# A change to a kernel

A Trainium2 kernel in raw Bass. Each change is traced through the code before it is run; then its result is given, and at the end why.

## The inputs

From the reference program:

~~~python
kernel_name = 'mk_gnn_resnorm_d2_gnn_r32_1b0e1d'
~~~

The reference program's inputs, by name, type and shape:

~~~text
x: float32 [3125, 128]
src: int32 [53125]
dst: int32 [53125]
edge_type_3: int32 [53125]
edge_weight: float32 [53125]
L0_gnn_W_self1: float32 [128, 150]
L0_gnn_W_neigh1: float32 [128, 150]
L0_gnn_b1: float32 [150]
L0_gnn_W_self2: float32 [150, 128]
L0_gnn_W_neigh2: float32 [150, 128]
L0_gnn_b2: float32 [128]
L1_gnn_W: float32 [3, 128, 128]
L1_gnn_gamma: float32 [128]
L1_gnn_beta: float32 [128]
L1_gnn_running_mean: float32 [128]
L1_gnn_running_var: float32 [128]
~~~

## The kernel

This version passes the check below. Parts that the changes do not touch are left out, as marked.

~~~python
# ... lines 1 to 4 stand in the diff
F16 = mybir.dt.float16
BF16 = mybir.dt.bfloat16
I32 = mybir.dt.int32
ALU = mybir.AluOpType
ACT = mybir.ActivationFunctionType
AX = mybir.AxisListType
P = 125
SLOTS = 5
BANK = 512
# ... lines 14 to 20 stand in the diff
BUILD_BANKS = 3
LAG = 2
RANKS = 128
X_LIMIT, WEIGHT_LIMIT, BIAS_LIMIT, EDGE_LIMIT = 32.0, 0.2, 16.0, 500.0
LOW = 2048.0
def gnn_block(nc, x, edges, ew, w_self1, w_neigh1, b1, w_self2, w_neigh2, b2,
# ... lines 27 to 29 left out
    N, F = x.shape
    H = w_self1.shape[1]
    R = w_rel.shape[0]
    LISTS = edges.shape[0]
    GATHERED, HIGH, LOWER, FULL, DENSE = (k * BANK for k in (3, 4, 5, 6, 7))
    TILES, CHUNKS = N // P, E // P
    H2 = H - F
    TRIPS = CHUNKS // SLOTS
    DTRIPS = TILES // SLOTS
# ... lines 39 to 41 left out
    COLS = TILES * J
    KEYS = TILES + 1
    BUCKETS = KEYS * TILES
    HALF = BUCKETS // 2
# ... lines 46 to 48 left out
    FIELDS = 4
    SLOT_WORDS = (P * KEYS + TILES * FIELDS * KEYS) // 2
# ... lines 51 to 55 left out
    with ExitStack() as ctx:
        def sb(name, shape, dt=F32):
            return ctx.enter_context(nc.sbuf_tensor(name, shape, dt))
        def sem(name):
            return ctx.enter_context(nc.semaphore(name))
        def sems(name, n=SLOTS):
            return [sem(f"{name}{k}") for k in range(n)]
# ... lines 63 to 67 left out
                def cut(shape, dt=F32):
                    n = 1
                    for d in shape[1:]:
                        n *= d
                    words = -(-n * mybir.dt.size(dt) // 4)
                    assert at[0] + words <= size // 4, (name, shape)
                    ap = whole[0:shape[0], at[0]:at[0] + words]
                    at[0] += words
                    if dt != F32:
                        ap = ap.bitcast(dt)
                    ap = ap[:, 0:n]
                    if len(shape) == 3:
                        ap = ap.rearrange("p (a b) -> p a b", b=shape[2])
                    if len(shape) == 4:
                        ap = ap.rearrange("p (a b c) -> p a b c", b=shape[2], c=shape[3])
                    return ap
# ... lines 84 to 90 left out
        ps = ctx.enter_context(nc.psum_tensor("ps", [128, 8 * BANK], F32))
        acc = ps
        DEG = BANKS * BANK
        x_sb = sb("x_sb", [P, TILES, F])
        w1s = sb("w1s", [F, H])
        w1n = sb("w1n", [F, H])
# ... lines 97 to 108 left out
        flag_f = sb("flag_f", [1, 5])
# ... lines 110 to 115 left out
        slots = region("slots", 11704)
        adj = big()([P, TILES, TILES * P], BF16)
        xhl = features()([P, TILES, XW], F16)
        ghl = pairs()([P, TILES, 2 * F], F16)
        cut = big()
# ... lines 121 to 124 left out
        win_w = cut([P, TILES, J])
        bucket = cut([P, KEYS, COLS], F16)
        before = cut([P, KEYS, COLS], F16)
# ... lines 128 to 130 left out
        values = cut([P, FIELDS, COLS], F16)
        record = cut([P, SLOTS, FIELDS * KEYS * JP], F16)
        lower = cut([P, P], F16)
        ident_h = cut([P, P], F16)
        ones_h = cut([P, P], F16)
        ones_f = cut([P, 1])
        outside_h = cut([128, 16], F16)
        ones_all = cut([128, 1], F16)
        flag_row = cut([1, 2, HALF])
        outside = cut([128, 16])
        src_n, dst_n, src_hi, src_lo, dst_hi, dst_lo, tile_of, is_in, is_self, typ_n, is_r1 = (
            cut([P, COLS]) for _ in range(11))
        rel_row = cut([P, COLS], I32)
        cut = pairs()
        src_hot = [cut([RANKS, P * w], BF16) for w in SPLIT]
        dst_hot = [cut([RANKS, P * w], BF16) for w in SPLIT]
        cut = slots()
# ... lines 148 to 152 left out
        is_out = pairs()([128, TILES * F])
        cut = slots()
        row_x = cut([128, SLOTS, F])
        row_m = cut([128, SLOTS, F])
        cols = cut([F, SLOTS, 2 * 128])
        low = cut([P, 2, F])
        ones_r = sb("ones_r", [RANKS, 1], BF16)
        cut = features()
        y_slot = cut([P, SLOTS, R * F])
# ... lines 162 to 182 stand in the diff
        place_typ = [None, cut([RANKS, TILES, KEYS], F16), cut([RANKS, TILES, KEYS], F16)]
        hots = [cut([RANKS, 5, P * w], F16) for w in SPLIT]
        x1_self = cut([P, 2, F])
        a02 = cut([P, RING, 2 * P], F16)
        a1 = cut([P, RING, P])
        sum_high = cut([F, 2 * P])
        dense_sums = cut([F, 3, P])
        cut = big()
# ... lines 191 to 199 left out
        cut = slots()
# ... lines 201 to 203 left out
        cut = features()
        g_g_sb = cut([P, TILES, F])
        cut = pairs()
# ... lines 207 to 215 left out
        cut = big(2 * TILES * F + 12 * CHUNKS + N + P + SLOTS * (1 + F))
        g_y_sb = cut([P, TILES, R * F])
        g_lo_hot = cut([P, SLOTS, P])
# ... lines 219 to 225 stand in the diff
        starts_counted = sem("starts_counted")
        limits_checked, limits_summed = sem("limits_checked"), sem("limits_summed")
# ... lines 228 to 233 stand in the diff
        numbers_ready = sem("numbers_ready")
        ranks_parts = sem("ranks_parts")
        ranks_summed = sem("ranks_summed")
# ... lines 237 to 240 left out
        hots_ready = sems("hots_ready", 2)
# ... lines 242 to 247 left out
        pairs_ready = sem("pairs_ready")
# ... lines 249 to 262 left out
        sums2_ready = sem("sums2_ready")
# ... lines 264 to 266 left out
        x1_kept = sem("x1_kept")
# ... lines 268 to 271 left out
        y_stored = sems("y_stored")
        place_made = sem("place_made")
        idx_ready = sem("idx_ready")
        landed = sems("landed")
# ... lines 276 to 282 stand in the diff
        block_kept = sem("block_kept")
        block_used = sem("block_used")
        self_copied = sem("self_copied")
        sums_copied = sem("sums_copied")
        sums_joined = sem("sums_joined")
# ... lines 288 to 290 left out
        slots_saved = sem("slots_saved")
        bn_root = sem("bn_root")
# ... lines 293 to 295 left out
        out_stored = sems("out_stored")
        conv_step, self_step, conv2_step, norm_step = (sem(n) for n in ("conv_step", "self_step", "conv2_step", "norm_step"))
# ... lines 298 to 339 left out
        def nth(trip, k):
            return trip * SLOTS + (k + 1 - SLOTS)
        def one(t):
            return bass.ds(t, 1)
        def conv_bank(k, a=0, b=BANK):
            return bank(k + 1, a, b)
        def pipeline(eng, step):
            def trip(i, first=False, last=False):
                for k in range(SLOTS + (DEPTH if last else 0)):
                    back = lambda d, k=k: (i * SLOTS + (k - d), (k - d) % SLOTS, i + (k - d) // SLOTS)
                    has = lambda d, k=k: (not first or k - d >= 0) and (not last or k - d < SLOTS)
# ... lines 351 to 357 left out
        def window_loads(eng, queue, first, end):
            eng.wait_ge(starts_ready, 1)
            with eng.Fori(first, end) as t:
                start = eng.value_load(start_i[0:1, one(t)], min_val=0, max_val=E - WINDOW)
                eng.dma_start(win[:, :, bass.ds(t * J, J)],
                              edges[:, bass.ds(start, WINDOW)].rearrange("a (p j) -> p a j", j=J)).then_inc(WIN_IN[queue], 16)
        @block.sync
# ... lines 365 to 371 stand in the diff
            sp.dma_start(w2[:, F:2 * F], w_self2[0:F, :]).then_inc(W_IN, 16)
            sp.dma_start(w2t[:, 0:F], w_neigh2[F:H, :]).then_inc(W_IN, 16)
# ... lines 374 to 379 left out
            with sp.If(fits):
                sp.wait_ge(numbers_ready, 1)
                sp.dma_start(rows_dram, rel_row).then_inc(rows_saved, 16)
                sp.dma_start(scales_dram[:, 0:COLS], dst_lo).then_inc(rows_saved, 16)
                sp.dma_start(scales_dram[:, COLS:2 * COLS], src_n).then_inc(rows_saved, 16)
                sp.wait_ge(sorted_kept, nth(DTRIPS + 1, SLOTS - 1))
                sp.wait_ge(ident_made, 4)
                sp.dma_start(slots_dram, slots_saved_part).then_inc(slots_saved, 16)
# ... lines 388 to 407 stand in the diff
                    sp.dma_start(nodes[:, bass.ds(q * 2, 2), :], result[:, bass.ds(q * 2, 2), :]).then_inc(out_stored[0], 16)
                sp.wait_ge(out_ready, TILES)
                sp.dma_start(nodes[:, TILES - 1, :], result[:, TILES - 1, :]).then_inc(out_stored[0], 16)
                sp.wait_ge(out_stored[0], 16 * (PAIRS + 1))
            with sp.Else():
# ... lines 413 to 430 left out
                sp.dma_start(out.rearrange("(t p) f -> p t f", p=P), x_sb[:]).then_inc(any_out_stored, 16)
                sp.wait_ge(any_out_stored, 16)
        @block.gpsimd
        def _(pool):
# ... lines 435 to 446 left out
            iota(tile_of.rearrange("p (t j) -> p t j", j=J), [[1, TILES], [0, J]]).then_inc(consts, 1)
            pool.wait_ge(consts, 2)
            nc.gpsimd.affine_select(out=ident[:], in_=ident[:], compare_op=ALU.not_equal, fill=1.0, base=0,
                                    pattern=[[-1, 128]], channel_multiplier=1)
            nc.gpsimd.affine_select(out=ident_h, in_=ident_h, compare_op=ALU.not_equal, fill=1.0, base=0,
# ... lines 452 to 458 stand in the diff
                               ew[bass.ds(start, WINDOW)].rearrange("(p j) -> p j", j=J)).then_inc(WINW_IN, 16)
            iota(rank_iota, [[1, RANKS], [0, JP]]).then_inc(ident_made, 1)
# ... lines 461 to 464 left out
            with pool.If(fits):
                for k in range(SLOTS):
                    pool.wait_ge(sums2_ready, nth(DTRIPS, k))
                iota(place_f, [[1, P]], base=1).then_inc(place_made, 1)
                for k in range(SLOTS):
                    pool.wait_ge(y_stored[k], 16 * DTRIPS)
                def gather(q, u, fresh):
# ... lines 472 to 474 left out
                    pool.sem_inc(issued, 1)
# ... lines 476 to 484 left out
            with pool.Else():
# ... lines 486 to 488 left out
                for layer, table in enumerate((x, g_table, y_table)):
                    if layer == 1:
                        for k in range(SLOTS):
                            pool.wait_ge(any_g_stored[k], 16 * DTRIPS)
                    if layer == 2:
                        for k in range(SLOTS):
                            pool.wait_ge(any_y_stored[k], 16 * DTRIPS)
                    with pool.Fori(layer * TRIPS, (layer + 1) * TRIPS) as i:
                        for k in range(SLOTS):
                            pool.wait_ge(any_idx_ready, nth(i + 1, k))
                            pool.wait_ge(any_chunk_done, nth(i + 1, k))
                            pool.sem_inc(any_issued, 1)
# ... lines 501 to 503 left out
        @block.scalar
        def _(act):
# ... lines 506 to 512 stand in the diff
                copy = lambda o, a: nc.scalar.activation(o, a, ACT.Copy)
                for k in range(SLOTS):
                    act.sem_inc(sorted_kept, 1)
                    act.sem_inc(y_kept, 1)
                act.sem_inc(blocks_kept, GROUPS)
                act.sem_inc(self_kept, 1)
                with act.Fori(0, DTRIPS) as i:
                    for k in range(SLOTS):
                        act.wait_ge(sorted_out, nth(i + 2, k))
                        copy(buckets[:, one(i * SLOTS + k), :],
                             ps[:, k * BANK:k * BANK + FIELDS * KEYS].rearrange("p (a f) -> p a f", a=1)).then_inc(sorted_kept, 1)
                act.wait_ge(rows_saved, 48)
                with act.Fori(0, TILES) as t:
                    for g in range(GROUPS):
                        n = min(4, TILES - 4 * g)
                        act.wait_ge(blocks_ready, t * GROUPS + g + 1)
                        copy(adj[:, one(t), 4 * g * P:(4 * g + n) * P],
                             ps[0:P, g * BANK:g * BANK + n * P].rearrange("p (a f) -> p a f", a=1)).then_inc(blocks_kept, 1)
                    act.wait_ge(self_ready, t + 2)
                    copy(self_count[:, one(t)], ps[0:P, 7 * BANK:7 * BANK + 1]).then_inc(self_kept, 1)
                act.wait_ge(W_IN, 16 * 9)
                act.wait_ge(slots_saved, 16)
                def first_conv(back, has):
                    if has(0):
                        t, k, _ = back(0)
                        act.wait_ge(g_ready, t + 1)
                        copy(row_x[0:P, k, :], x_sb[:, one(t), :].rearrange("p a f -> p (a f)")).then_inc(row_ready, 1)
                    if has(1):
                        t, k, _ = back(1)
# ... lines 542 to 544 left out
                    if has(2):
                        t, k, _ = back(2)
# ... lines 547 to 550 left out
                    if has(3):
                        t, k, _ = back(3)
# ... lines 553 to 557 left out
                copy(wrT, ps[:, 7 * BANK:7 * BANK + R * F]).then_inc(wr_kept, 1)
                def second_conv(back, has):
                    if has(0):
                        t, k, _ = back(0)
                        act.wait_ge(var2_ready, t + 1)
                        nc.scalar.activation(rstd[:, k:k + 1], mv[:, k, 1:2], ACT.Sqrt, bias=eps[0:P, :]).then_inc(root2_ready, 1)
# ... lines 564 to 570 stand in the diff
                        t, k, i = back(3)
                        act.wait_ge(y_ready, t + (SLOTS + 1))
                        if not isinstance(i, int) or i > 0:
                            act.wait_ge(y_stored[k], 16 * i)
                        copy(y_slot[:, k, :], conv_bank(k, 0, R * F)[0:P, :]).then_inc(y_kept, 1)
                pipeline(act, second_conv)
                act.wait_ge(L1_IN, 16 * 3)
                def feed(q, u, fresh):
                    if not fresh:
                        act.wait_ge(tile_done, q - 1)
# ... lines 581 to 589 stand in the diff
                    act.wait_ge(block_used, q * KEYS + KEYS)
                    if not fresh:
                        act.wait_ge(dense_done, q)
                    copy(sum_high, ps[:, HIGH:HIGH + 2 * P])
                    nc.scalar.activation(dense_sums[:, 2, :], ps[:, FULL:FULL + P], ACT.Copy, scale=1.0 / WEIGHT_SCALE).then_inc(sums_copied, 1)
# ... lines 595 to 597 left out
                def keep_blocks(q, u, first=False, last=False):
# ... lines 599 to 602 left out
                    copy(x1_self[:, u, :], x_sb[:, one(q * 2), :].rearrange("p a f -> p (a f)")).then_inc(self_copied, 1)
                    for b in range(KEYS):
                        act.wait_ge(block_built, q * KEYS + b + 1)
                        if not (first and b < RING):
                            act.wait_ge(block_used, q * KEYS + previous_use(b, RING))
# ... lines 608 to 610 left out
                        copy(a1[:, at, :], ps[0:P, o + 2 * P:o + 3 * P]).then_inc(block_kept, 1)
# ... lines 612 to 625 left out
            with act.Else():
# ... lines 627 to 659 left out
                with act.Fori(0, DTRIPS) as i:
# ... lines 661 to 663 left out
                    for k in range(SLOTS):
                        act.wait_ge(any_turned1, nth(i + 2, k))
                        nc.scalar.copy(g_cols[:, k, 0, 0:P], acc[:, k * BANK:k * BANK + P]).then_inc(any_cols1_ready, 1)
# ... lines 667 to 674 left out
        def _(dve):
            V = nc.vector
            steps = [0]
            def step(instruction):
                steps[0] += 1
                instruction.then_inc(dve_step, 1)
                dve.wait_ge(dve_step, steps[0])
            dve.wait_ge(DST_IN, 16)
            step(V.memset(before_lim, 0.0))
            for t in range(1, TILES):
                step(V.tensor_scalar(below, dst_all, float(t * P), None, ALU.is_lt, ALU.add,
                                     accum_out=before_lim[:, t:t + 1]))
            V.memset(rank, 0.0).then_inc(starts_counted, 1)
            dve.wait_ge(starts_summed, 1)
            V.tensor_scalar(start_i[:], ps[0:1, 7 * BANK:7 * BANK + TILES], float(E - WINDOW), None,
                            ALU.min).then_inc(starts_ready, 1)
            dve.wait_ge(high_ready, 1)
# ... lines 692 to 699 stand in the diff
            step(V.tensor_copy(dst_lo, win[:, 1, :]))
            step(V.tensor_copy(src_lo, win[:, 3, :]))
            step(V.tensor_tensor(src_lo, src_lo, dst_lo, ALU.not_equal))
            step(V.tensor_tensor(is_self, src_n, dst_lo, ALU.is_equal))
            step(V.tensor_tensor(is_self, is_self, src_lo, ALU.mult))
            for node, hi in ((src_n, src_hi), (dst_lo, dst_hi)):
# ... lines 706 to 710 left out
            step(V.scalar_tensor_tensor(out=dst_lo, in0=dst_hi, scalar=-float(P), in1=dst_lo, op0=ALU.mult, op1=ALU.add))
            step(V.tensor_scalar(dst_n, src_hi, -1.0, float(TILES), ALU.mult, ALU.add))
            step(V.tensor_tensor(dst_n, dst_n, is_self, ALU.mult))
            step(V.tensor_tensor(dst_n, dst_n, src_hi, ALU.add))
            step(V.scalar_tensor_tensor(out=dst_n, in0=dst_n, scalar=1.0, in1=is_in, op0=ALU.add, op1=ALU.mult))
            for b in range(KEYS):
                mark = V.tensor_scalar(bucket[:, b, :], dst_n, float(b + 1), None, ALU.is_equal)
# ... lines 718 to 739 stand in the diff
            V.tensor_scalar(flag_f[0:1, 2:3], flag_f[0:1, 0:1], float(RANKS), None, ALU.is_le)
            step(V.tensor_scalar(flag_f[0:1, 3:4], flag_f[0:1, 1:2], float(E), None, ALU.is_equal))
            step(V.tensor_tensor(flag_f[0:1, 3:4], flag_f[0:1, 3:4], flag_f[0:1, 4:5], ALU.mult))
            V.tensor_tensor(flag_i[:], flag_f[0:1, 2:3], flag_f[0:1, 3:4], ALU.mult).then_inc(flag_ready, 1)
            dve.wait_ge(flag_ready, 1)
            fits = dve.value_load(flag_i[0:1, 0:1], min_val=0, max_val=1)
# ... lines 746 to 775 stand in the diff
                with dve.Fori(0, DTRIPS) as i:
                    for k in range(SLOTS):
                        dve.wait_ge(sorted_out, nth(i + 1, k))
                        V.tensor_tensor(rank_hot[:, k, :].rearrange("p (r j) -> p r j", j=JP), rank_iota,
                                        rank[:, one(i * SLOTS + k), :].broadcast_to([P, RANKS, JP]),
                                        ALU.is_equal)
                        here = bass.ds((i * SLOTS + k) * J, J)
# ... lines 783 to 788 left out
                dve.wait_ge(pairs_ready, 1)
                for k in range(SLOTS):
                    dve.wait_ge(sorted_kept, nth(DTRIPS + 1, k))
                dve.wait_ge(slots_saved, 16)
# ... lines 793 to 826 left out
                def self_part(t, k):
# ... lines 828 to 836 left out
                    V.tensor_tensor(low[:, k % 2, :], g,
                                    ghl[:, one(t), 0:F].rearrange("p a f -> p (a f)"), ALU.subtract).then_inc(bank_free, 1)
# ... lines 839 to 841 left out
                def first_conv(back, has):
                    if has(1):
                        mean(*back(1)[0:2])
                    if has(4):
                        self_part(*back(4)[0:2])
# ... lines 847 to 849 left out
                def second_conv(back, has):
                    if has(0):
                        t, k, _ = back(0)
                        s = t * 4
                        xt = x_sb[:, one(t), :].rearrange("p a f -> p (a f)")
                        dve.wait_ge(sums2_ready, t + 1)
                        V.tensor_scalar(low[:, k % 2, :], conv_bank(k, F, 2 * F)[0:P, :], deg_inv[:, one(t)],
                                        1.0 / LOW, ALU.mult, ALU.mult).then_inc(conv2_step, 1)
                        dve.wait_ge(conv2_step, s + 1)
                        V.scalar_tensor_tensor(out=low[:, k % 2, :], in0=conv_bank(k, 0, F)[0:P, :],
                                               scalar=deg_inv[:, one(t)], in1=low[:, k % 2, :],
                                               op0=ALU.mult, op1=ALU.add).then_inc(conv2_step, 1)
                        dve.wait_ge(conv2_step, s + 2)
                        V.tensor_tensor(row_m[0:P, k, :], low[:, k % 2, :], xt, ALU.add).then_inc(conv2_step, 1)
# ... lines 864 to 866 left out
                        dve.sem_inc(wait_taken, 1)
                        V.bn_aggr(mv[:, k, :], stats[:, k, :]).then_inc(var2_ready, 1)
                    if has(1):
                        t, k, _ = back(1)
                        dve.wait_ge(root2_ready, t + 1)
                        V.reciprocal(rstd[:, k:k + 1], rstd[:, k:k + 1]).then_inc(root_inv, 1)
                        dve.wait_ge(root_inv, t + 1)
# ... lines 874 to 879 stand in the diff
                for r in (1, 2):
                    step(V.tensor_scalar(place_typ[r], dst_typ, -float(r * TYPE_STEP), None, ALU.add))
                def one_hots(q, h, fresh=False):
                    w, at = SPLIT[h], h * SPLIT[0]
                    if not fresh:
                        dve.wait_ge(block_built, q * KEYS + (at + w - KEYS))
                    t = one(q * 2)
                    hot = lambda v: hots[h][:, v, :].rearrange("p (n b) -> p n b", b=w)
                    col = lambda f: records[:, t, f * KEYS + at:f * KEYS + at + w].broadcast_to([RANKS, P, w])
                    typ = lambda r: place_typ[r][:, t, at:at + w].broadcast_to([RANKS, P, w])
                    V.tensor_tensor(hot(4), places[h], typ(1), ALU.is_equal).then_inc(hot1_step, 1)
                    V.tensor_tensor(hot(0), places[h], col(0), ALU.is_equal)
                    V.tensor_tensor(hot(1), places[h], col(1), ALU.is_equal)
                    V.tensor_tensor(hot(2), places[h], typ(2), ALU.is_equal)
                    dve.wait_ge(hot1_step, q * 4 + (2 * h + 1))
# ... lines 895 to 915 stand in the diff
                    for j in range(J):
                        c = (q * 2 + 1) * J + j
# ... lines 918 to 923 stand in the diff
                    xt = x_sb[:, one(t), :].rearrange("p a f -> p (a f)")
                    z = z_t[:, kind, :]
# ... lines 926 to 928 left out
                    V.tensor_tensor(z, ps[0:P, o:o + F], xt, ALU.add).then_inc(read, 1)
                    dve.wait_ge(read, q + 1)
                    V.tensor_tensor(z, z, bn_a, ALU.mult).then_inc(norm_step, 1)
                    dve.wait_ge(norm_step, s + 1)
                    V.tensor_tensor(z, z, bn_b, ALU.add).then_inc(norm_step, 1)
# ... lines 934 to 938 left out
                    dve.sem_inc(wait_taken, 1)
                    V.bn_aggr(mv[:, kind, :], stats[:, kind, :]).then_inc(var3_ready, 1)
                def norm_out(q, kinds=2):
                    dve.wait_ge(root3_ready, q + 1)
                    V.reciprocal(rstd[:, 0:kinds], rstd[:, 0:kinds]).then_inc(root_inv3, 1)
                    dve.wait_ge(root_inv3, q + 1)
                    for kind in range(kinds):
                        V.tensor_scalar(result[:, one(q * 2 + kind), :].rearrange("p a f -> p (a f)"), z_t[:, kind, :],
                                        mv[:, kind, 0:1], rstd[:, kind:kind + 1],
                                        ALU.subtract, ALU.mult).then_inc(out_ready, 1)
                def pair(q, u, last=False):
                    join_sums(q - 1)
                    norm_in(q - 1, 1)
                    one_hots(q, 1)
                    norm_in(q - 1, 0)
                    if not last:
                        destinations(q, u, isinstance(q, int) and q < 2)
# ... lines 956 to 963 stand in the diff
                        pair(i * 2 - u, u)
                pair(PAIRS - 1, 1)
                pair(PAIRS, 0, last=True)
                join_sums(PAIRS)
                norm_in(PAIRS, 0, alone=True)
                norm_out(PAIRS, 1)
            with dve.Else():
                dve.wait_ge(WINW_IN, 16 * TILES)
                steps = [0]
                def step(instruction):
                    steps[0] += 1
                    instruction.then_inc(any_dve_step, 1)
                    dve.wait_ge(any_dve_step, steps[0])
                flat = "p t f -> p (t f)"
                for k in range(SLOTS):
                    dve.sem_inc(any_g_kept, 1)
# ... lines 980 to 1063 left out
                V.tensor_tensor(g_bn_b[:], g_bn[:, 1, :], g_bn_b[:], ALU.subtract).then_inc(any_x1_ready, 1)
                dve.wait_ge(any_x1_ready, 1)
                for k in range(SLOTS):
                    dve.wait_ge(any_y_stored[k], 16 * DTRIPS)
# ... lines 1068 to 1077 left out
        def _(pe):
            mm = nc.tensor.matmul
            pe.wait_ge(starts_counted, 1)
            pe.wait_ge(consts, 1)
            mm(ps[0:1, 7 * BANK:7 * BANK + TILES], ones_f, before_lim, start=True, stop=True).then_inc(starts_summed, 1)
            pe.wait_ge(buckets_marked, 1)
            pe.wait_ge(ident_made, 1)
# ... lines 1085 to 1099 stand in the diff
                for k in range(SLOTS):
                    for credit in (sorted_out, g_ready, y_ready):
# ... lines 1102 to 1111 stand in the diff
                        pe.wait_ge(sorted_kept, nth(i + 1, k))
                        hot = rank_hot[:, k, :].rearrange("p (r j) -> p r j", j=JP)
                        fields = record[:, k, :].rearrange("p (g j) -> p g j", j=JP)
                        for j in range(J):
                            last = mm(bank(k, 0, FIELDS * KEYS), hot[:, :, j], fields[:, :, j],
                                      start=(j == 0), stop=(j == J - 1))
                        last.then_inc(sorted_out, 1)
                for k in range(SLOTS):
                    pe.wait_ge(sorted_kept, nth(DTRIPS + 1, k))
                with pe.Fori(0, TILES) as t:
                    for h, w in enumerate(SPLIT):
# ... lines 1123 to 1125 left out
                        for b in range(w):
# ... lines 1127 to 1135 left out
                            last = mm(ps[0:P, g * BANK + n * P:g * BANK + (n + 1) * P], s_hot[:, :, b], d_hot[:, :, b],
# ... lines 1137 to 1143 left out
                def first_conv(back, has):
                    if has(0):
                        t, k, _ = back(0)
                        pe.wait_ge(bank_free, t + 1)
                        for b in range(TILES):
                            last = mm(conv_bank(k, 0, 2 * F + 1)[0:P, :],
# ... lines 1150 to 1152 left out
                    if has(1):
                        t, k, _ = back(1)
# ... lines 1155 to 1158 left out
                    if has(2):
                        t, k, _ = back(2)
# ... lines 1161 to 1167 left out
                    if has(3):
                        t, k, _ = back(3)
# ... lines 1170 to 1182 left out
                def second_conv(back, has):
                    if has(0):
                        t, k, _ = back(0)
                        pe.wait_ge(y_kept, t + 1)
                        for b in range(TILES):
                            last = mm(conv_bank(k, 0, 2 * F)[0:P, :],
# ... lines 1189 to 1191 left out
                    if has(2):
                        t, k, _ = back(2)
                        pe.wait_ge(x1_ready, t + 1)
                        nc.tensor.transpose(conv_bank(k, 384, 384 + P), row_x[0:P, k, :], ident[0:P, 0:P]).then_inc(turned2, 1)
                    if has(3):
                        t, k, _ = back(3)
# ... lines 1198 to 1203 left out
                def dense_out(q):
# ... lines 1205 to 1208 left out
                    for n, r in enumerate((0, 2, 1)):
                        last = mm(ps[0:P, DENSE:DENSE + F], dense_sums[:, n, :], wrT[:, r * F:(r + 1) * F],
# ... lines 1211 to 1224 left out
                def use(q, b, u):
                    pe.wait_ge(block_kept, q * KEYS + b + 1)
                    at = b % RING
                    first, last = b == 0, b == KEYS - 1
# ... lines 1229 to 1235 left out
                    mm(ps[:, FULL:FULL + P], x1_self[:, u, :] if last else x_sb[:, b, :], a1[:, at, :],
                       start=first, stop=last).then_inc(block_used, 1)
                def dense(q, u, first=False):
                    for b in range(KEYS + LAG):
                        if b < KEYS:
                            build(q, b, first)
                        if b == LAG and not first:
                            pe.wait_ge(sums_joined, q)
                            pe.wait_ge(sums_copied, q)
# ... lines 1245 to 1248 left out
                def gathered(q, u, i, first=False):
                    pe.wait_ge(dst_ready, q + 1)
                    if not first:
                        pe.wait_ge(acc_read, q)
                    pe.wait_ge(landed[u], (i + 1) * (16 * J))
                    for j in range(J):
# ... lines 1255 to 1261 stand in the diff
                    for u in (1, 0):
                        dense(i * 2 - u, u)
                        gathered(i * 2 - u, u, i - u)
# ... lines 1265 to 1268 left out
            with pe.Else():
                mm = nc.tensor.matmul
# ... lines 1271 to 1273 left out
                for k in range(SLOTS):
                    for credit in (any_chunk_done, any_deg_used, any_turned, any_turned1):
                        pe.sem_inc(credit, 1)
# ... lines 1277 to 1286 left out
                def aggregate(layer):
                    for b in range(BANKS):
                        clear(b)
                    with pe.Fori(layer * TRIPS, (layer + 1) * TRIPS) as i:
                        for k in range(SLOTS):
                            pe.wait_ge(any_landed[k], 16 * i + 16)
                            pe.wait_ge(any_onehot_ready, nth(i + 1, k))
                            for t in range(TILES):
                                last = mm(acc[0:P, t * F:(t + 1) * F], g_onehot[:, k, t * P:(t + 1) * P], g_feat[:, k, :],
# ... lines 1296 to 1360 left out
~~~

## The check

Each version is built for the chip and then run in the instruction-level simulator with its race detector on. The run must end, and the outputs must be finite and agree with the reference within bounds. A version can fail by a data race, a semaphore race, a deadlock, NaN or inf, wrong values, a read of memory that it has not written, or a refusal by the build. The simulator fills memory that was never written with NaN and refuses most reads of bytes that still belong to an earlier tile.

## Change 1, to the kernel above

~~~diff
--- before.py
+++ after.py
@@ -1,4 +1,5 @@
 from contextlib import ExitStack
+import numpy as np
 import concourse.bass as bass
 from concourse import mybir
 F32 = mybir.dt.float32
@@ -14,7 +15,7 @@
 ROUND = 12582912.0
 J = 19
 JP = 20
-EARLY = 14
+WINDOW_SHARES = (9, 18)
 DEPTH = 4
 TYPE_STEP = 128
 WEIGHT_SCALE = 64.0
@@ -162,21 +163,21 @@
         wr = cut([F, R * F])
         wrT = cut([F, R * F])
         cut = big()
-        x1hl = ghl
+        x1hl = cut([P, TILES, 2 * F], F16)
         rows_in = cut([P, COLS], I32)
         scales_in = cut([P, 2 * COLS])
+        slots_in = cut([RANKS, SLOT_WORDS])
+        bn = cut([P, 4, F])
+        FREED = -(-(TILES * F + 3 * COLS + SLOT_WORDS + 4 * F) * 4 // (N * 2))
+        bn_s = cut([P, F])
+        bn_a = cut([P, F])
+        bn_b = cut([P, F])
         idx_t = cut([P, 2, J], I32)
         feat_t = cut([P, 2, J * F])
         dst_t = cut([P, 2, J * P])
         place_f = cut([P, P])
-        bn = cut([P, 4, F])
-        bn_s = cut([P, F])
-        bn_a = cut([P, F])
-        bn_b = cut([P, F])
         z_t = cut([P, 2, F])
         result = cut([P, TILES, F])
-        x1_low = result.rearrange("p t f -> p (t f)")
-        slots_in = cut([RANKS, SLOT_WORDS])
         places = [slots_in[:, a * P // 2:(a + w) * P // 2].bitcast(F16).rearrange("p (n b) -> p n b", b=w)
                   for a, w in ((0, SPLIT[0]), (SPLIT[0], SPLIT[1]))]
         records = slots_in[:, KEYS * P // 2:SLOT_WORDS].bitcast(F16).rearrange("p (t g) -> p t g", g=FIELDS * KEYS)
@@ -219,7 +220,7 @@
         any_hT = cut([F, SLOTS, P])
         any_hTt = cut([H2, SLOTS, P])
         DST_IN, X_IN, W_IN, WINW_IN = (sem(n) for n in ("DST_IN", "X_IN", "W_IN", "WINW_IN"))
-        WIN_IN = sems("WIN_IN", 2)
+        WIN_IN = sems("WIN_IN", 3)
         consts = sem("consts")
         ident_made = sem("ident_made")
         dve_step = sem("dve_step")
@@ -228,6 +229,7 @@
         starts_summed = sem("starts_summed")
         starts_ready = sem("starts_ready")
         buckets_marked = sem("buckets_marked")
+        prefixes_counted = sem("prefixes_counted")
         buckets_counted = sem("buckets_counted")
         flag_ready = sem("flag_ready")
         rows_saved = sem("rows_saved")
@@ -276,7 +278,7 @@
         issued = sem("issued")
         dst_ready = sem("dst_ready")
         tile_done = sem("tile_done")
-        x1_high = sem("x1_high")
+        low_step = sem("low_step")
         x1_pairs = sem("x1_pairs")
         hots_made = sems("hots_made", 2)
         block_built = sem("block_built")
@@ -365,7 +367,7 @@
         def _(sp):
             sp.dma_start(dst_all, dst.rearrange("(p c) -> p c", p=P)).then_inc(DST_IN, 16)
             sp.dma_start(x_sb[:], x.rearrange("(t p) f -> p t f", p=P)).then_inc(X_IN, 16)
-            window_loads(sp, 0, 0, EARLY)
+            window_loads(sp, 0, 0, WINDOW_SHARES[0])
             sp.dma_start(w1s[:], w_self1).then_inc(W_IN, 16)
             sp.dma_start(w1n[:], w_neigh1).then_inc(W_IN, 16)
             sp.dma_start(w2[:, 0:F], w_neigh2[0:F, :]).then_inc(W_IN, 16)
@@ -388,20 +390,24 @@
                 for k in range(SLOTS):
                     sp.wait_ge(sums_ready, nth(DTRIPS, k))
                 sp.dma_start(wr.rearrange("o (r i) -> o r i", r=R), w_rel.rearrange("r o i -> o r i")).then_inc(WR_IN, 16)
-                with sp.Fori(0, DTRIPS) as i:
+                def store_rows(i):
                     for k in range(SLOTS):
                         sp.wait_ge(y_kept, nth(i + 2, k))
                         sp.dma_start(
                             y_table.rearrange("(r n) f -> n r f", r=R)[bass.ds((i * SLOTS + k) * P, P), :, :],
                             y_slot[:, k, :].rearrange("p (r f) -> p r f", r=R)).then_inc(y_stored[k], 16)
-                for k in range(SLOTS):
-                    sp.wait_ge(sums2_ready, nth(DTRIPS, k))
+                with sp.Fori(0, DTRIPS - 2) as i:
+                    store_rows(i)
+                sp.wait_ge(sums2_ready, FREED)
                 sp.wait_ge(rows_saved, 48)
+                sp.wait_ge(slots_saved, 16)
                 sp.dma_start(rows_in, rows_dram).then_inc(L1_IN, 16)
                 sp.dma_start(scales_in, scales_dram).then_inc(L1_IN, 16)
                 sp.dma_start(slots_in, slots_dram).then_inc(L1_IN, 16)
                 for k, v in enumerate((gamma, beta, run_mean, run_var)):
                     sp.dma_start(bn[:, k, :], v.rearrange("(a f) -> a f", a=1).partition_broadcast(P)).then_inc(BN_IN, 16)
+                for i in (DTRIPS - 2, DTRIPS - 1):
+                    store_rows(i)
                 nodes = out.rearrange("(t p) f -> p t f", p=P)
                 with sp.Fori(0, PAIRS) as q:
                     sp.wait_ge(out_ready, q * 2 + 2)
@@ -452,7 +458,7 @@
                                     pattern=[[-1, P]], channel_multiplier=1)
             nc.gpsimd.affine_select(out=lower, in_=lower, compare_op=ALU.is_gt, fill=0.0, base=0,
                                     pattern=[[1, P]], channel_multiplier=-1).then_inc(ident_made, 1)
-            pool.wait_ge(starts_ready, 1)
+            window_loads(pool, 2, WINDOW_SHARES[1], TILES)
             with pool.Fori(0, TILES) as t:
                 start = pool.value_load(start_i[0:1, one(t)], min_val=0, max_val=E - WINDOW)
                 pool.dma_start(win_w[:, one(t), :].rearrange("p a j -> p (a j)"),
@@ -506,7 +512,7 @@
             act.wait_ge(X_IN, 16)
             act.wait_ge(consts, 1)
             nc.scalar.activation(xhl[:, :, 0:F], x_sb[:], ACT.Copy).then_inc(high_ready, 1)
-            window_loads(act, 1, EARLY, TILES)
+            window_loads(act, 1, WINDOW_SHARES[0], WINDOW_SHARES[1])
             act.wait_ge(flag_ready, 1)
             fits = act.value_load(flag_i[0:1, 0:1], min_val=0, max_val=1)
             with act.If(fits):
@@ -564,7 +570,8 @@
                     if has(2):
                         t, k, _ = back(2)
                         act.wait_ge(x1_ready, t + 1)
-                        copy(x_sb[:, one(t), :].rearrange("p a f -> p (a f)"), row_x[0:P, k, :]).then_inc(x1_kept, 1)
+                        copy(x_sb[:, one(t), :].rearrange("p a f -> p (a f)"), row_x[0:P, k, :])
+                        copy(x1hl[:, one(t), 0:F].rearrange("p a f -> p (a f)"), row_x[0:P, k, :]).then_inc(x1_kept, 1)
                         act.wait_ge(turned2, t + 1)
                         copy(cols[:, k, 0:P], conv_bank(k, 384, 384 + P)).then_inc(cols2_ready, 1)
                     if has(3):
@@ -581,9 +588,6 @@
                     copy(idx_t[:, u, :], rows_in[:, bass.ds((q * 2 + 1) * J, J)]).then_inc(idx_ready, 1)
                 for q in range(2):
                     feed(q, q, True)
-                for k in range(SLOTS):
-                    act.wait_ge(x1_kept, nth(DTRIPS, k))
-                copy(x1hl[:, :, 0:F], x_sb[:]).then_inc(x1_high, 1)
                 act.wait_ge(BN_IN, 16 * 4)
                 nc.scalar.activation(bn_s, bn[:, 3, :], ACT.Sqrt, bias=eps[0:P, :]).then_inc(bn_root, 1)
                 def copy_sums(q, fresh):
@@ -692,8 +696,17 @@
             xl = x_low.rearrange("p (t f) -> p t f", f=F)
             step(V.tensor_tensor(xl, x_sb[:], xhl[:, :, 0:F], ALU.subtract))
             V.tensor_scalar(xhl[:, :, F:2 * F], xl, LOW, None, ALU.mult).then_inc(pairs_ready, 1)
-            dve.wait_ge(WIN_IN[0], 16 * EARLY)
-            dve.wait_ge(WIN_IN[1], 16 * (TILES - EARLY))
+            def count_outside(c, checks, limit):
+                n, width = checks.shape
+                step(V.tensor_scalar(is_out[0:n, 0:width], checks, limit, None, ALU.is_gt, ALU.add,
+                                     accum_out=outside[0:n, 2 * c:2 * c + 1]))
+                step(V.tensor_scalar(is_out[0:n, 0:width], checks, -limit, None, ALU.is_lt, ALU.add,
+                                     accum_out=outside[0:n, 2 * c + 1:2 * c + 2]))
+            dve.wait_ge(pairs_ready, 1)
+            step(V.memset(outside, 0.0))
+            count_outside(0, x_sb[:].rearrange("p t f -> p (t f)"), X_LIMIT)
+            for queue, tiles in enumerate(np.diff((0, *WINDOW_SHARES, TILES)).tolist()):
+                dve.wait_ge(WIN_IN[queue], 16 * tiles)
             dve.wait_ge(consts, 2)
             V.tensor_copy(src_n, win[:, 0, :])
             V.tensor_copy(typ_n, win[:, 2, :])
@@ -718,22 +731,41 @@
             mark.then_inc(buckets_marked, 1)
             dve.wait_ge(W_IN, 16 * 9)
             dve.wait_ge(WINW_IN, 16 * TILES)
-            dve.wait_ge(pairs_ready, 1)
-            step(V.memset(outside, 0.0))
-            checked = ((x_sb[:].rearrange("p t f -> p (t f)"), X_LIMIT), (w1s[:], WEIGHT_LIMIT), (w1n[:], WEIGHT_LIMIT),
+            checked = ((w1s[:], WEIGHT_LIMIT), (w1n[:], WEIGHT_LIMIT),
                        (w2[:], WEIGHT_LIMIT), (w2t[:], WEIGHT_LIMIT), (b1a[:], BIAS_LIMIT), (b1b[:], BIAS_LIMIT),
                        (win_w.rearrange("p t j -> p (t j)"), EDGE_LIMIT))
             for c, (checks, limit) in enumerate(checked):
-                n, width = checks.shape
-                step(V.tensor_scalar(is_out[0:n, 0:width], checks, limit, None, ALU.is_gt, ALU.add,
-                                     accum_out=outside[0:n, 2 * c:2 * c + 1]))
-                step(V.tensor_scalar(is_out[0:n, 0:width], checks, -limit, None, ALU.is_lt, ALU.add,
-                                     accum_out=outside[0:n, 2 * c + 1:2 * c + 2]))
+                count_outside(c + 1, checks, limit)
             V.tensor_copy(outside_h, outside).then_inc(limits_checked, 1)
+            marks = bucket.rearrange("p b (t j) -> p (b t) j", j=J)
+            ahead = before.rearrange("p b (t j) -> p (b t) j", j=J)
+            dve.wait_ge(prefixes_counted, 1)
+            for h in range(2):
+                step(V.tensor_copy(ahead[:, h * HALF:(h + 1) * HALF, 0:1],
+                                   ps[0:P, (2 + h) * BANK:(2 + h) * BANK + HALF].rearrange("p (c a) -> p c a", a=1)))
+            for j in range(1, J):
+                step(V.tensor_tensor(ahead[:, :, j], ahead[:, :, j - 1], marks[:, :, j - 1], ALU.add))
+            V.tensor_tensor(before, before, bucket, ALU.mult).then_inc(ranks_parts, 1)
+            dve.wait_ge(WINW_IN, 16 * TILES)
+            V.scalar_tensor_tensor(out=rel_row, in0=typ_n, scalar=float(N), in1=src_n, op0=ALU.mult, op1=ALU.add)
+            V.tensor_scalar(is_r1, typ_n, 1.0, None, ALU.is_equal)
+            step(V.scalar_tensor_tensor(out=dst_lo, in0=dst_lo, scalar=1.0, in1=is_in, op0=ALU.add, op1=ALU.mult))
+            step(V.tensor_scalar(src_n, win_w.rearrange("p t j -> p (t j)"), 1.0, 0.5, ALU.add, ALU.mult))
+            V.tensor_tensor(src_n, src_n, is_r1, ALU.mult).then_inc(dve_step, 1)
+            steps[0] += 1
+            step(V.tensor_scalar(is_r1, is_r1, -1.0, 1.0, ALU.mult, ALU.add))
+            V.tensor_tensor(src_n, src_n, is_r1, ALU.add).then_inc(numbers_ready, 1)
+            dve.wait_ge(numbers_ready, 1)
+            V.tensor_scalar(values[:, 0, :], src_lo, 1.0, None, ALU.add)
+            V.scalar_tensor_tensor(out=values[:, 1, :], in0=typ_n, scalar=float(TYPE_STEP), in1=dst_lo,
+                                   op0=ALU.mult, op1=ALU.add)
+            step(V.tensor_scalar(values[:, 2, :], src_n, WEIGHT_SCALE, None, ALU.mult))
+            step(V.scalar_tensor_tensor(out=values[:, 3, :], in0=src_n, scalar=WEIGHT_SCALE, in1=values[:, 2, :],
+                                        op0=ALU.mult, op1=ALU.subtract))
             dve.wait_ge(buckets_counted, 1)
             step(V.tensor_copy(flag_row, ps[0:1, 0:2 * BANK].rearrange("p (b c) -> p b c", b=2)[:, :, 0:HALF]))
             dve.wait_ge(limits_summed, 1)
-            step(V.tensor_reduce(flag_f[0:1, 4:5], ps[0:1, 7 * BANK:7 * BANK + 16], AX.X, ALU.add))
+            step(V.tensor_reduce(flag_f[0:1, 4:5], ps[0:1, 4 * BANK:4 * BANK + 16], AX.X, ALU.add))
             V.tensor_scalar(flag_f[0:1, 4:5], flag_f[0:1, 4:5], 0.5, None, ALU.is_lt)
             V.tensor_reduce(flag_f[0:1, 0:1], flag_row, AX.XY, ALU.max)
             step(V.tensor_reduce(flag_f[0:1, 1:2], flag_row, AX.XY, ALU.add))
@@ -746,30 +778,6 @@
             with dve.If(fits):
                 for k in range(SLOTS):
                     dve.sem_inc(bank_free, 1)
-                dve.wait_ge(WINW_IN, 16 * TILES)
-                V.scalar_tensor_tensor(out=rel_row, in0=typ_n, scalar=float(N), in1=src_n, op0=ALU.mult, op1=ALU.add)
-                V.tensor_scalar(is_r1, typ_n, 1.0, None, ALU.is_equal)
-                step(V.scalar_tensor_tensor(out=dst_lo, in0=dst_lo, scalar=1.0, in1=is_in, op0=ALU.add, op1=ALU.mult))
-                step(V.tensor_scalar(src_n, win_w.rearrange("p t j -> p (t j)"), 1.0, 0.5, ALU.add, ALU.mult))
-                V.tensor_tensor(src_n, src_n, is_r1, ALU.mult).then_inc(dve_step, 1)
-                steps[0] += 1
-                step(V.tensor_scalar(is_r1, is_r1, -1.0, 1.0, ALU.mult, ALU.add))
-                V.tensor_tensor(src_n, src_n, is_r1, ALU.add).then_inc(numbers_ready, 1)
-                dve.wait_ge(numbers_ready, 1)
-                V.tensor_scalar(values[:, 0, :], src_lo, 1.0, None, ALU.add)
-                V.scalar_tensor_tensor(out=values[:, 1, :], in0=typ_n, scalar=float(TYPE_STEP), in1=dst_lo,
-                                       op0=ALU.mult, op1=ALU.add)
-                step(V.tensor_scalar(values[:, 2, :], src_n, WEIGHT_SCALE, None, ALU.mult))
-                step(V.scalar_tensor_tensor(out=values[:, 3, :], in0=src_n, scalar=WEIGHT_SCALE, in1=values[:, 2, :],
-                                            op0=ALU.mult, op1=ALU.subtract))
-                marks = bucket.rearrange("p b (t j) -> p (b t) j", j=J)
-                ahead = before.rearrange("p b (t j) -> p (b t) j", j=J)
-                for h in range(2):
-                    step(V.tensor_copy(ahead[:, h * HALF:(h + 1) * HALF, 0:1],
-                                       ps[0:P, (2 + h) * BANK:(2 + h) * BANK + HALF].rearrange("p (c a) -> p c a", a=1)))
-                for j in range(1, J):
-                    step(V.tensor_tensor(ahead[:, :, j], ahead[:, :, j - 1], marks[:, :, j - 1], ALU.add))
-                V.tensor_tensor(before, before, bucket, ALU.mult).then_inc(ranks_parts, 1)
                 dve.wait_ge(ranks_summed, 1)
                 step(V.tensor_copy(rank[:, :, 0:J], ps[0:P, 7 * BANK:7 * BANK + COLS].rearrange("p (t j) -> p t j", j=J)))
                 dve.wait_ge(ident_made, 2)
@@ -874,6 +882,14 @@
                         dve.wait_ge(y_ready, t + 1)
                         V.tensor_scalar(row_x[0:P, k, :], row_m[0:P, k, :], mv[:, k, 0:1], rstd[:, k:k + 1],
                                         ALU.subtract, ALU.mult).then_inc(x1_ready, 1)
+                    if has(3):
+                        t, k, _ = back(3)
+                        dve.wait_ge(x1_kept, t + 1)
+                        V.tensor_tensor(low[:, k % 2:k % 2 + 1, :], x_sb[:, one(t), :], x1hl[:, one(t), 0:F],
+                                        ALU.subtract).then_inc(low_step, 1)
+                        dve.wait_ge(low_step, t + 1)
+                        V.tensor_scalar(x1hl[:, one(t), F:2 * F], low[:, k % 2:k % 2 + 1, :], LOW, None,
+                                        ALU.mult).then_inc(x1_pairs, 1)
                 pipeline(dve, second_conv)
                 dve.wait_ge(L1_IN, 16 * 3)
                 dst_typ = records[:, :, KEYS:2 * KEYS]
@@ -895,21 +911,6 @@
                     V.tensor_tensor(hot(3), hot(4), col(2), ALU.mult).then_inc(hot1_step, 1)
                     dve.wait_ge(hot1_step, q * 4 + (2 * h + 2))
                     V.tensor_tensor(hot(4), hot(4), col(3), ALU.mult).then_inc(hots_made[h], 1)
-                one_hots(0, 0, True)
-                dve.wait_ge(x1_high, 1)
-                step(V.tensor_tensor(result, x_sb[:], x1hl[:, :, 0:F], ALU.subtract))
-                step(V.tensor_scalar(x1hl[:, :, F:2 * F], result, LOW, None, ALU.mult))
-                dve.sem_inc(x1_pairs, 1)
-                dve.wait_ge(bn_root, 1)
-                step(V.reciprocal(bn_s, bn_s))
-                step(V.tensor_tensor(bn_a, bn_s, bn[:, 0, :], ALU.mult))
-                step(V.tensor_tensor(bn_b, bn_a, bn[:, 2, :], ALU.mult))
-                step(V.tensor_tensor(bn_b, bn[:, 1, :], bn_b, ALU.subtract))
-                dve.wait_ge(place_made, 1)
-                def join_sums(q):
-                    dve.wait_ge(sums_copied, q + 1)
-                    V.scalar_tensor_tensor(out=dense_sums[:, 0:2, :].rearrange("p a n -> p (a n)"), in0=ps[:, LOWER:LOWER + 2 * P],
-                                           scalar=1.0 / LOW, in1=sum_high, op0=ALU.mult, op1=ALU.add).then_inc(sums_joined, 1)
                 def destinations(q, u, fresh=False):
                     if not fresh:
                         dve.wait_ge(tile_done, q - 1)
@@ -918,6 +919,19 @@
                         made = V.tensor_scalar(dst_t[:, u, j * P:(j + 1) * P], place_f, scales_in[:, one(c)],
                                                scales_in[:, one(c + COLS)], ALU.is_equal, ALU.mult)
                     made.then_inc(dst_ready, 1)
+                one_hots(0, 0, True)
+                dve.wait_ge(place_made, 1)
+                one_hots(0, 1, True)
+                destinations(0, 0, True)
+                dve.wait_ge(bn_root, 1)
+                step(V.reciprocal(bn_s, bn_s))
+                step(V.tensor_tensor(bn_a, bn_s, bn[:, 0, :], ALU.mult))
+                step(V.tensor_tensor(bn_b, bn_a, bn[:, 2, :], ALU.mult))
+                step(V.tensor_tensor(bn_b, bn[:, 1, :], bn_b, ALU.subtract))
+                def join_sums(q):
+                    dve.wait_ge(sums_copied, q + 1)
+                    V.scalar_tensor_tensor(out=dense_sums[:, 0:2, :].rearrange("p a n -> p (a n)"), in0=ps[:, LOWER:LOWER + 2 * P],
+                                           scalar=1.0 / LOW, in1=sum_high, op0=ALU.mult, op1=ALU.add).then_inc(sums_joined, 1)
                 def norm_in(q, kind, alone=False):
                     s = q * 8 + (0 if kind or alone else 4)
                     t = q * 2 + kind
@@ -956,8 +970,6 @@
                     norm_out(q - 1)
                     if not last:
                         one_hots(q + 1, 0)
-                one_hots(0, 1, True)
-                destinations(0, 0, True)
                 one_hots(1, 0)
                 with dve.Fori(1, PAIRS // 2) as i:
                     for u in (1, 0):
@@ -1085,15 +1097,20 @@
             marks = bucket.rearrange("p b (t j) -> p (b t) j", j=J)
             for h in range(2):
                 for j in range(J):
-                    mm(ps[0:1, h * BANK:h * BANK + HALF], ones_h[:, 0:1], marks[:, h * HALF:(h + 1) * HALF, j],
-                       start=(j == 0), stop=(j == J - 1))
+                    last = mm(ps[0:P, (2 + h) * BANK:(2 + h) * BANK + HALF], lower, marks[:, h * HALF:(h + 1) * HALF, j],
+                              start=(j == 0), stop=(j == J - 1))
+            last.then_inc(prefixes_counted, 1)
             for h in range(2):
                 for j in range(J):
-                    last = mm(ps[0:P, (2 + h) * BANK:(2 + h) * BANK + HALF], lower, marks[:, h * HALF:(h + 1) * HALF, j],
+                    last = mm(ps[0:1, h * BANK:h * BANK + HALF], ones_h[:, 0:1], marks[:, h * HALF:(h + 1) * HALF, j],
                               start=(j == 0), stop=(j == J - 1))
             last.then_inc(buckets_counted, 1)
             pe.wait_ge(limits_checked, 1)
-            mm(ps[0:1, 7 * BANK:7 * BANK + 16], ones_all, outside_h, start=True, stop=True).then_inc(limits_summed, 1)
+            mm(ps[0:1, 4 * BANK:4 * BANK + 16], ones_all, outside_h, start=True, stop=True).then_inc(limits_summed, 1)
+            pe.wait_ge(ranks_parts, 1)
+            for b in range(KEYS):
+                last = mm(ps[0:P, 7 * BANK:7 * BANK + COLS], ident_h, before[:, b, :], start=(b == 0), stop=(b == KEYS - 1))
+            last.then_inc(ranks_summed, 1)
             pe.wait_ge(flag_ready, 1)
             fits = pe.value_load(flag_i[0:1, 0:1], min_val=0, max_val=1)
             with pe.If(fits):
@@ -1102,10 +1119,6 @@
                         pe.sem_inc(credit, 1)
                 pe.sem_inc(first_used, 1)
                 pe.sem_inc(self_ready, 1)
-                pe.wait_ge(ranks_parts, 1)
-                for b in range(KEYS):
-                    last = mm(ps[0:P, 7 * BANK:7 * BANK + COLS], ident_h, before[:, b, :], start=(b == 0), stop=(b == KEYS - 1))
-                last.then_inc(ranks_summed, 1)
                 with pe.Fori(0, DTRIPS) as i:
                     for k in range(SLOTS):
                         pe.wait_ge(rank_hot_ready, nth(i + 1, k))
@@ -1255,7 +1268,7 @@
                         last = mm(ps[0:P, GATHERED:GATHERED + F], dst_t[:, u, j * P:(j + 1) * P],
                                   feat_t[:, u, j * F:(j + 1) * F], start=(j == 0), stop=(j == J - 1))
                     last.then_inc(tile_done, 1)
-                pe.wait_ge(x1_pairs, 1)
+                pe.wait_ge(x1_pairs, TILES)
                 dense(0, 0, True)
                 gathered(0, 0, 0, True)
                 with pe.Fori(1, PAIRS // 2) as i:
~~~

### Trace

1. Hunks in order.
 - numpy import; `EARLY` becomes `WINDOW_SHARES = (9, 18)`.
 - `big` is relaid: `x1hl` is its own buffer, `slots_in` and `bn` move up, `FREED` is new, `x1_low` goes.
 - Third `WIN_IN`; `prefixes_counted`; `low_step` replaces `x1_high`.
 - SP loads 9 windows, splits the y stores, and loads layer 3 inputs after `sums2_ready` reaches `FREED`.
 - Pool loads windows 18 to TILES; ACT loads 9 to 18.
 - ACT writes `x1hl` per tile; its bulk copy and `x1_kept` waits go.
 - DVE: x limit check early, rank prefixes and edge numbers before the flag, limits in bank 4, x1 low parts per tile, one-hots reordered.
 - PE: prefixes first, rank matmuls before the flag, `x1_pairs` waited to TILES.

2. Sizes. J is 19 and COLS = TILES·19 sits in one 512-word bank. TILES is a multiple of 5, and an odd last tile is stored alone, so 25 fits. Then N = 3125, COLS = 475, KEYS = 26, HALF = 325, DTRIPS = 5. Full-partition uses such as `x1_self` into `ps[:, FULL:...]` give F = 128. SLOT_WORDS = (3250 + 2600)/2 = 2925.

3. Window split. `np.diff((0, 9, 18, 25)).tolist()` is 9, 9, 7. SP has tiles 0..8, ACT 9..17, Pool 18..24, each on its own semaphore, so the thresholds 144, 144 and 112 are full totals. Pool's `window_loads` contains the `starts_ready` wait that the hunk removes. The transfer is the same plain copy, legal from Pool, and the `win` columns are disjoint.

4. Early limit check. `is_out` lies in `pairs`, perhaps near `x_low`, whose line is left out. DVE waits `pairs_ready` after its last `xl` read before writing `is_out`. `outside` is memset under `step`, x takes columns 0..1, and seven later checks take 2..15. Sixteen columns match `outside_h`.

5. PSUM before the flag. PE writes prefixes to banks 2 and 3, then counts to 0 and 1. DVE reads banks 2 and 3 after `prefixes_counted`, while PE is at most in 0, 1, 4. The Trainium skill's PSUM page makes two engines in one bank and quadrant an error. The rank matmul writes bank 7 after `ranks_parts`, which DVE raises only after its prefix reads and long after reading `start_i` from bank 7. Limits moved to bank 4, so DVE's `flag_f` read does not meet the rank matmul. PE's first `sorted_out` writes to banks 0..4 follow `flag_ready`, raised after those DVE reads.

6. Does the new order cycle? DVE: `buckets_marked`, `limits_checked`, wait `prefixes_counted`, `ranks_parts`, wait `buckets_counted`, wait `limits_summed`, flag. PE: prefixes, counts, wait `limits_checked`, sum, wait `ranks_parts`, ranks, wait flag. Every wait points back to something already passed.

7. Hoisted numbers. `src_n` is rewritten after the bucket marks were computed from `dst_n`; `win_w` has `WINW_IN` at 400. The product reading `is_r1` is followed by a step overwriting `is_r1`, an in-order write after read on DVE. Rank matmuls read `before`, which DVE does not touch again before `ranks_summed` in the If. In the Else nothing printed waits for `ranks_summed`, so a late PE read of `before` could meet reuse of the region; those lines are left out, and inputs meeting the limits take the If.

8. `big` layout in words: x1hl 3200, rows 475, scales 950, slots 2925, bn 512, ending at 8062, or 32248 bytes. One `adj` tile row is 3125·2 = 6250 bytes, so `FREED` = ceil(5.16) = 6, covering 37500 bytes. The rest (bn_s..bn_b 384, idx 38, feat 4864, dst 4750, place_f 125, z_t 256, result 3200, place_typ 650, hots 8125, x1_self 256, sums 625) gives 31335 plus 375·RING. `adj` alone needs 39063 words, so a RING up to 20 fits.

9. Is `adj[:, 0..5, :]` dead at `sums2_ready` = 6? The build loop stores block row t as `adj[:, one(t), ...]`, with sources on partitions and a source tile per block; the conv line is left out, but output tile t needs exactly that row. `sums2_ready` has no printed credit: DVE waits `t + 1` for tile t. Six means tiles 0..5 are read. ACT and DVE write `x1hl` tile t at bytes 512t..512t+511 after tile t was summed: tile 0 in row 0, tile 12 in rows 0..1, tile 24 in row 1. All are finished rows, and the SP loads start at byte 12800.

10. Buffers past byte 32248: are they written too early now that `L1_IN` no longer implies 25 sums? ACT reaches `feed` after `y_ready` for tile 24, which PE raises after that tile's sums. DVE has waited `sums2_ready` 25. Pool still waits `nth(DTRIPS, k)` = 21..25 before `place_f`, and gathers follow. Each user has its own ordering.

11. SP stores. Trips 0, 1, 2 wait `y_kept` up to 20 (five credits), then loads, then trips 3 and 4 wait 21..25 and 26..30. ACT in trip 4 waits `y_stored[k]` at 64, which trip 3 supplies. The loads between need only six sums and finished DRAM saves, so ACT is not starved. `slots_saved` is waited before `slots_in` is read back.

12. DVE stage 3 at step m waits `x1_kept` = m−2 for tile m−3. ACT makes that at step m−1, needing `var2_ready` m and `x1_ready` m−2, both from earlier DVE steps. For m = 3, tile 0; a middle m = 12, tile 9; the drain reaches m = 27, tile 24, inside DEPTH = 4. `low_step` counts 1..25.

13. `low[:, k % 2]` is shared with stage 0. Stage 0 waits its writes at `s + 1` and `s + 2`; its last read precedes stage 3's write in DVE order. Stage 3's write is waited by `low_step`, and the next stage 0 overwrites after the last read issued. The shapes [P, 1, F] agree.

14. Removed ACT waits on `x1_kept`: `keep_blocks` reads `x_sb` that ACT wrote, and a same-engine read after write needs a semaphore by the Trainium skill's synchronisation rules. For q = 0 it reads tile 0; DVE waited `x1_kept` for tile 0 at step 3 and then raised `var2_ready` values that ACT waited. Later q follow `block_built`, which PE raises after `x1_pairs` = 25. That chain closes it.

15. DVE reorder: `hot1_step` still runs 1, 2, 3, 4 for q = 0; `place_made` and `L1_IN` precede `destinations`. `bn_root` comes from ACT after `BN_IN` = 64, whose four loads need no later step.

16. Forecast: the riskiest new access is the early SP loads and `x1hl` over live `adj`, closed by `sp.wait_ge(sums2_ready, FREED)` and ACT's `x1_ready` wait. Only unprinted Else lines leave doubt; a pass is expected.

Verdict before the run: it passes the check (chance of passing: 83 in 100).

### Result

The version failed with a data race.

~~~text
RaceCondition: Single-core race (core 0)
WRITE(slots) without proper synchronization with prior op READ(slots) which is DVE instruction #617, but this WRITE is only synchronized with DVE instructions through #616.
Prior Instruction I-4048 : DVE TensorScalarPtr wait:S[low_step]>=1 out=[dt.float16@big_set+128:[[78126, 125], [1, 128]]] in=[dt.float32@slots_set+2560:[[2926, 125], [1, 128]], 2048] op0=AluOpType.mult reverse0=False op1=AluOpType.bypass reverse1=False apply_transpose=False is_tensor_scalar_addr=False is_scalar_tensor_tensor=False is_tensor_tensor_scan=False negate_second_output=False  update:S[x1_pairs]++1
Current Instruction I-4050 : DVE TensorScalarPtr wait:S[sums2_ready]>=5 out=[dt.float32@slots_set+2560:[[2926, 125], [1, 128]]] in=[dt.float32@ps_set+2688:[[4096, 125], [1, 128]], dt.float32@deg_inv_set+4:[[25, 125], [1, 1]], 0.00048828125] op0=AluOpType.mult reverse0=False op1=AluOpType.mult reverse1=False apply_transpose=False is_tensor_scalar_addr=False is_scalar_tensor_tensor=False is_tensor_tensor_scan=False negate_second_output=False  update:S[conv2_step]++1
~~~

## Trying a fix

The write of I-4050 waits `sums2_ready` at 5, so it is stage 0 of tile 4 filling `low[:, 0]` in `slots`. The unsynchronised read is I-4048, DVE #617, stage 3 of tile 0: it waits `low_step` at 1 and reads the same `low[:, 0]`, since k is 0 there and 4 in tile 4. DVE waits prove completion only through #616, the subtraction. Program order does not cover the last read. The added `has(3)` block set this off: it raises `x1_pairs`, but DVE never waits for it. Step 13 wrongly took issue order as enough. A repair can make DVE wait for each stage 3 read before the next stage 0 write. Waiting `x1_pairs` at t + 1 inside stage 3 serves every tile, trip boundaries and the drain, without special first-trip cases in stage 0.

~~~diff
--- before.py
+++ after.py
@@ -891,4 +891,5 @@
                         V.tensor_scalar(x1hl[:, one(t), F:2 * F], low[:, k % 2:k % 2 + 1, :], LOW, None,
                                         ALU.mult).then_inc(x1_pairs, 1)
+                        dve.wait_ge(x1_pairs, t + 1)
                 pipeline(dve, second_conv)
                 dve.wait_ge(L1_IN, 16 * 3)
~~~

Each stage 3 multiplication raises `x1_pairs` once, in tile order, so t + 1 counts exactly its own read and cannot stall DVE. The next use of either half of `low` then follows that completion. PE still waits for `TILES`, which is unchanged. No space or new semaphore is needed. The remaining risk is a second fault in layer 3, where the relaid `big` buffers and the removed `x1_kept` waits have not yet been exercised; their printed orderings look closed. Chance of passing: 82 in 100.

The patched version passed the check.

The pass confirms that the missing wait was the fault and that no second one lay behind it in this check; the patched version was not run on a chip. The patch cures the fault. The try's "cannot stall DVE" holds only in that the wait cannot deadlock: it does hold DVE until the multiplication has completed. The wait stands in every stage 3, drain included, though stage 0 of the next step reuses the same half only when stage 3's k is 0. The relaid buffers were not tested alone.

## Why change 1 failed

The deciding rule is the checker's: on VectorE a write over bytes that an earlier instruction reads needs a wait or an explicit drain that covers the reader, the in-place `is_r1` pair of step 7 apart. Before the change DVE's `second_conv` had no `has(3)` block, so no scaling read `low` there. Harm on a chip is unclear: the Trainium skill's VectorE page describes a flush between ops, says that an unheld op starts earlier, and measures only reads after writes as stale.

The trace in hindsight. Step 13 reached the place and closed it wrongly: "the next stage 0 overwrites after the last read issued". Step 12 had the indices needed, since stage 3 handles tile m−3 at step m, but step 13 never computed k % 2 for that tile and the next step's.

Step 7 used the same argument, "an in-order write after read on DVE", for the `src_n` product and the overwrite of `is_r1`. Its reason is equally weak. That pair also stands in the starting kernel and in the patched version, and both passed; no printed line explains why the checker accepts it.

Two side counts were also wrong, without bearing on the fault. Step 8 gave 375·RING for the ring buffers, but `a02` is F16, so it takes 125·RING words and `a1` another 125·RING, 250·RING in all. Step 9 put tile 24 of `x1hl` in row 1, but bytes 12288 to 12799 cross byte 12500 into row 2, which is also finished by then. Step 16 left doubt only in the unprinted Else lines, while the fault stood in printed lines of the If.

To carry over. When a new pipeline stage borrows a rotating scratch buffer, compute the slot of its last reader and of the next writer, here `k % 2` across a five-slot rotation. Then find a wait that covers that reader, even when both are on VectorE.
